# A change to a kernel

A Trainium2 kernel in raw Bass. Each change is traced through the code before it is run; then its result is given, and at the end why.

## The inputs

From the reference program:

~~~python
kernel_name = 'mk_adj_preln_d1_adj_r2_2b2e38'
_drawn_inputs = setup_inputs
def setup_inputs(seed: int=0):
    np.random.seed(seed)
    _w = jnp.asarray
    def _rec_inputs():
        import jax
        import jax.numpy as jnp
        _gk = jax.random.key(seed)
        x = -0.0002928 + 1 * jax.random.normal(jax.random.fold_in(_gk, 1), (4096, 256), jnp.float32)
        _a = jax.random.bernoulli(jax.random.fold_in(_gk, 2), 0.00390625, (4096, 4096))
        adj = _a.astype(jnp.int32)
        return (x, adj)
    x, adj = _rec_inputs()
    def _L0_gnn_setup():
        import jax, jax.numpy as jnp
        import numpy as np
        N = 4096
        IN_F = 256
        OUT_F = 256
        ALPHA = 0.2
        key = jax.random.key(seed)
        k1, k2, k3, k4, k5 = jax.random.split(key, 5)
        inp = jax.random.normal(k1, (N, IN_F), dtype=jnp.float32)
        adj = jax.random.randint(k2, (N, N), 0, 2, dtype=jnp.int32)
        W1 = jax.random.normal(k3, (IN_F, OUT_F), dtype=jnp.float32) * (1.0 / np.sqrt(IN_F))
        b1 = jnp.zeros((OUT_F,), dtype=jnp.float32)
        a = jax.random.normal(k4, (2 * OUT_F,), dtype=jnp.float32) * (1.0 / np.sqrt(2 * OUT_F))
        a1 = a[:OUT_F]
        a2 = a[OUT_F:]
        b2 = jnp.zeros((), dtype=jnp.float32)
        return {'inp': inp, 'adj': adj, 'W1': W1, 'b1': b1, 'a1': a1, 'a2': a2, 'b2': b2}
    _L0_gnn_all = _L0_gnn_setup()
    _L0_gnn_in = {k: v for k, v in _L0_gnn_all.items() if k in ('W1', 'b1', 'a1', 'a2', 'b2')}
    del _L0_gnn_all
    return {'x': x, 'adj': adj, 'L0_gnn_W1': _L0_gnn_in['W1'], 'L0_gnn_b1': _L0_gnn_in['b1'], 'L0_gnn_a1': _L0_gnn_in['a1'], 'L0_gnn_a2': _L0_gnn_in['a2'], 'L0_gnn_b2': _L0_gnn_in['b2']}
def setup_inputs(seed=0):
    import zlib
    import numpy as np
    out = dict(_drawn_inputs(seed))
    spreads = {'L0_gnn_b1': (0.0, 0.1)}
    factors = {}
    for name, (base, spread) in spreads.items():
        noise = np.random.default_rng([zlib.crc32(name.encode()), seed]).standard_normal(out[name].shape)
        drawn = base * np.exp(spread * noise) if base else spread * noise
        out[name] = jnp.asarray(drawn.astype(out[name].dtype))
    for name, factor in factors.items():
        out[name] = (out[name] * factor).astype(out[name].dtype)
    return out
~~~

## The kernel

This version passes the check below. Parts that the changes do not touch are left out, as marked.

~~~python
from contextlib import ExitStack
import concourse.bass as bass
from concourse import mybir
P = 128
N = 4096
F = 256
KC = F // P
TILES = N // P
BANKS = 8
CW = BANKS * P
CHUNKS = N // CW
PAIRS = TILES // 2
SLOTS = 4
# ... lines 14 to 27 stand in the diff
def source(r, c):
    return r * (2 * SLOTS) + 2 * c
def ahead(ic, r, c, k):
    if c + k < SLOTS:
        return ic, r, c + k
    if r is LAST_ROUND:
        return ic + 1, 0, c + k - SLOTS
    return ic, r + 1, c + k - SLOTS
def at_least(n, least):
    return not isinstance(n, int) or n >= least
def build(nc, adj_t, x, W1, vectors, out):
    fp32, fp32r, i32 = mybir.dt.float32, mybir.dt.float32r, mybir.dt.int32
    ALU, ACT, AX = mybir.AluOpType, mybir.ActivationFunctionType, mybir.AxisListType
# ... lines 41 to 44 left out
    with ctx:
        def sb(name, shape, dt=fp32):
            return ctx.enter_context(nc.sbuf_tensor(name, shape, dt))
        def over(name, shape, dt, host, skip=0):
            return nc.alloc_sbuf_tensor_at(name, shape, dt, offset=nc.lookup_mloc(host).addr + skip)
        def sem(name):
            return ctx.enter_context(nc.semaphore(name))
        hp_hi = sb("hp_hi", [P, TILES, HW], fp32r)
        hp_lo = sb("hp_lo", [P, TILES, HW], fp32r)
        h_raw = over("h_raw", [P, TILES, HW], fp32, hp_lo)
        R = sb("R", [P, N])
        adj_s = sb("adj_s", [P, SLOTS, 2, CW], i32)
        adj_w = adj_s[:, :, :, :].bitcast(fp32)
        w_hi = sb("w_hi", [P, SLOTS, 2, CW], fp32r)
        w_lo = sb("w_lo", [P, SLOTS, 2, CW], fp32r)
        y = sb("y", [P, BANKS, HW])
# ... lines 61 to 83 stand in the diff
        rstd = sb("rstd", [P, TILES])
        shift = sb("shift", [P, TILES])
        eps = sb("eps", [P, 1])
        ba = sb("ba", [P, 2])
        hs = sb("hs", [P, KC, GROUPS])
        hsum = sb("hsum", [P, KC])
        h_sum = sb("h_sum", [P, HW])
        h_tiny = sb("h_tiny", [P, HW], fp32r)
        ones64 = sb("ones64", [P, P], fp32r)
        gm = sb("gm", [P, 8])
        p = sb("p", [P, TILES])
# ... lines 95 to 101 stand in the diff
        ps = ctx.enter_context(nc.psum_tensor("ps", [P, BANKS, 512], fp32))
        H0 = 2
        T0 = (0, 6)
        RB = (1, 6)
        x_in = [sem(f"x_in{g}") for g in range(GROUPS)]
        w_in = sem("w_in")
        vec_in = sem("vec_in")
        adj_in = [sem(f"adj_in{s}") for s in range(SLOTS)]
        pool_c = sem("pool_c")
        pool_l = sem("pool_l")
        stat_ready = sem("stat_ready")
        rstd_ready = sem("rstd_ready")
# ... lines 114 to 126 stand in the diff
        hsum_ps = sem("hsum_ps")
        pmax_ready = sem("pmax_ready")
        pmaxT_ready = sem("pmaxT_ready")
        g1_ready = sem("g1_ready")
        g_ps = sem("g_ps")
        g_ready = sem("g_ready")
        c_ready = sem("c_ready")
        p_ready = sem("p_ready")
        u_ready = sem("u_ready")
        rT_ready = sem("rT_ready")
# ... lines 137 to 146 stand in the diff
        hp_first = sem("hp_first")
        hp_whole = sem("hp_whole")
        hp_pair = sem("hp_pair")
        hp_ready = sem("hp_ready")
        signed = sem("signed")
        masked = sem("masked")
        hi_ready = sem("hi_ready")
# ... lines 154 to 172 left out
        def _(sp):
            def load_nodes(g):
                sp.dma_start(x_s[:, g * GT:(g + 1) * GT, :], x_v[:, g * GT:(g + 1) * GT, :]).then_inc(x_in[g], 16)
            def load_adj(n, s):
                sp.dma_start(adj_s[:, s, :, :], adj_t[ds(n, 1), :, :, :].rearrange("a p s c -> p (a s) c"))\
                    .then_inc(adj_in[s], 16)
            def load_x(ic):
                sp.dma_start(o_s[:, :, :], x_v[:, ds(ic * BANKS, BANKS), :]).then_inc(xo_in, 16)
            def store(ic, hf):
# ... lines 182 to 199 stand in the diff
            def chunk(ic, first=False, last=False):
                for r in range(ROUNDS):
                    for s in range(SLOTS):
                        n = pair_no(ic, r, s)
                        if not (last and r == LAST_ROUND):
                            sp.wait_ge(lo_ready, n + 1)
                            load_adj(n + SLOTS, s)
                        if not first and r in (2, 3) and s == 0:
                            store(ic - 1, r - 2)
                        if not last and (r, s) == (3, 3):
                            if not first:
                                sp.wait_ge(stored, ic * 32)
                            load_x(ic)
                        if last and (r, s) == (3, 0):
                            sp.wait_ge(lo_ready, n + 1)
                            sp.dma_start(x_end, x_v[:, (CHUNKS - 1) * BANKS:CHUNKS * BANKS, :]).then_inc(x_end_in, 16)
            chunk(0, first=True)
            with sp.Fori(1, CHUNKS - 1) as ic:
                chunk(ic)
            chunk(CHUNKS - 1, last=True)
            for ib in range(BANKS):
                if ib < BANKS - 1:
                    sp.wait_ge(o_end, ib + 1)
                else:
                    sp.wait_ge(o_last, 1)
                sp.dma_start(out_v[:, (CHUNKS - 1) * BANKS + ib, :], x_end[:, ib, :]).then_inc(stored_end, 16)
            sp.wait_ge(stored, (CHUNKS - 1) * 32)
            sp.wait_ge(stored_end, BANKS * 16)
        @block.gpsimd
        def _(pool):
            pool.memset(ones[:, :], 1.0).then_inc(pool_c, 1)
            pool.memset(ident[:, :], 0.0).then_inc(pool_c, 1)
# ... lines 232 to 244 stand in the diff
                link(pool.tensor_tensor(mo[:, 2, :], st[:, :, 2], st[:, :, 5], ALU.add))
                pool.tensor_scalar(mean[:, g * GT:(g + 1) * GT], mo[:, 0, :], 0.5, None, ALU.mult)
                pool.tensor_tensor(mo[:, 3, :], mo[:, 1, :], mo[:, 1, :], ALU.mult)
                link(pool.tensor_scalar(mo[:, 2, :], mo[:, 2, :], 4.0 / F, None, ALU.mult))
                pool.tensor_tensor(var[:, g * GT:(g + 1) * GT], mo[:, 3, :], mo[:, 2, :], ALU.add).then_inc(var_ready, 1)
            def exponents(g):
                tiles = slice(g * GT, (g + 1) * GT)
                pool.wait_ge(h_kept, 2 * (g + 1))
# ... lines 253 to 265 stand in the diff
                pool.wait_ge(elu_end, ib + 1)
# ... lines 267 to 285 stand in the diff
                if g >= 2:
                    act.wait_ge(h_ready, 2 * (g - 1))
                for kc in range(KC):
                    act.wait_ge(tp_ready, KC * g + kc + 1)
                    act.activation(hnT[:, g % 2, kc, :], ps[:, T0[g % 2] + kc, :], ACT.Relu,
# ... lines 291 to 297 stand in the diff
            def high(ic, r, c):
                n = pair_no(ic, r, c)
                act.wait_ge(masked, n + 1)
                if at_least(n, SLOTS):
                    act.wait_ge(pe_done, n - SLOTS + 1)
# ... lines 303 to 335 stand in the diff
                for jb in range(2):
                    act.activation(hp_hi[:, jb, :], h_raw[:, jb, :], ACT.Copy, scale=u[:, jb:jb + 1]).then_inc(hp_tile, 1)
            def scale_h(r, c):
                for s in range(2):
                    rows = h_raw[:, ds(source(r, c) + s, 1), :]
                    last = act.activation(rows, rows, ACT.Copy, scale=u[:, ds(source(r, c) + s, 1)])
                last.then_inc(hp_whole, 1)
            def round_h(r, c):
                pair = ds(source(r, c), 2)
                act.wait_ge(hp_whole, pair_no(0, r, c))
                act.activation(hp_hi[:, pair, :], h_raw[:, pair, :], ACT.Copy).then_inc(hp_pair, 1)
            def evacuate(ic):
                act.wait_ge(summed, 2 * ic + 1)
                for ib in range(BANKS):
                    if ib < BANKS - 1:
                        act.wait_ge(bank_done, ic * (BANKS - 1) + ib + 1)
                    else:
                        act.wait_ge(pe_done, ic * PAIRS + PAIRS)
                    act.activation(y[:, ib, :], ps[:, ib, 0:HW], ACT.Copy).then_inc(evacuated, 1)
# ... lines 355 to 359 left out
            def round_of(ic, r, first, last):
                inner = r is not FIRST_ROUND and r is not LAST_ROUND
                for c in range(SLOTS):
                    if first and not (r is LAST_ROUND and c == SLOTS - 1):
                        round_h(*ahead(ic, r, c, 1)[1:])
                    if first and not (r is LAST_ROUND and c >= SLOTS - 2):
                        scale_h(*ahead(ic, r, c, 2)[1:])
                    if inner and c == 1 and not first:
                        act.wait_ge(y_ready, ic)
                        act.wait_ge(summed, (ic - 1) * 2 + r)
                    if not (first and r is FIRST_ROUND and c == 0):
                        high(ic, r, c)
                    if r is FIRST_ROUND and c == 0 and not first:
                        evacuate(ic - 1)
                    if not (last and r is LAST_ROUND and c >= SLOTS - 2):
                        sign(*ahead(ic, r, c, 2))
                    if inner and not first and c in (1, 2):
                        exp_y(ic - 1, r - 1, (2 * c - 2, 2 * c - 1))
            def chunk(ic, first=False, last=False):
                round_of(ic, FIRST_ROUND, first, last)
                with act.Fori(1, ROUNDS - 1) as r:
                    round_of(ic, r, first, last)
                round_of(ic, LAST_ROUND, first, last)
            act.wait_ge(ones_col, 1)
# ... lines 384 to 389 stand in the diff
            chunk(CHUNKS - 1, last=True)
            for ib in range(BANKS):
                act.wait_ge(rd_end, ib + 1)
# ... lines 393 to 456 stand in the diff
                            else:
                                pe.wait_ge(hp_ready, m)
                        hh = hp_hi[:, ds(2 * m + s, 1), :]
                        hl = hp_lo[:, ds(2 * m + s, 1), :]
# ... lines 461 to 470 stand in the diff
            def last_pairs(ic, m, b, first, n):
# ... lines 472 to 480 stand in the diff
                            hl = hp_lo[:, ds(2 * (m + k) + s, 1), :]
                            end = k == n - 1 and s == 1
                            pe.matmul(acc, w_hi[:, b + k, s, col], hh, start=False, stop=False)
                            pe.matmul(acc, w_hi[:, b + k, s, col], hl, start=False, stop=False)
                            last = pe.matmul(acc, w_lo[:, b + k, s, col], hh, start=False, stop=end)
                    if ib < BANKS - 1:
                        last.then_inc(bank_done, 1)
                last.then_inc(pe_done, n)
            def chunk(ic, first=False, tail=1):
                for b in range(SLOTS):
                    pair(ic, b, b, first, begin=b == 0)
                with pe.Fori(1, ROUNDS - 1) as r:
                    for b in range(SLOTS):
                        pair(ic, r * SLOTS + b, b, first)
# ... lines 495 to 504 stand in the diff
            chunk(CHUNKS - 1, tail=2)
        @block.vector
        def _(dve):
            links = [0]
            def link(ins):
                links[0] += 1
                ins.then_inc(dve_c, 1)
                dve.wait_ge(dve_c, links[0])
            dve.sem_inc(summed, 1)
            dve.memset(eps[:, :], EPS).then_inc(eps_ready, 1)
            def statistics(g):
# ... lines 516 to 538 stand in the diff
                                      b1x[:, :].unsqueeze(1).broadcast_to([P, GT // 2, HW]), ALU.add).then_inc(h_kept, 1)
            def weights():
                dve.wait_ge(w_in, 16)
                dve.wait_ge(vec_in, 16)
                dve.tensor_copy(b1x[:, 0:F], vec[:, 2 * F:3 * F])
                dve.memset(b1x[:, F:HW], 0.0)
                for kc in range(KC):
                    for a, dst in ((0, w1a1[:, kc:kc + 1]), (1, W1x[:, kc, F:F + 1])):
                        last = dve.tensor_tensor_reduce(out=junk[:, 2 * kc + a, :], in0=W1x[:, kc, 0:F], in1=vec[:, a * F:(a + 1) * F],
                                                        scale=1.0, scalar=0.0, op0=ALU.mult, op1=ALU.add, accum_out=dst)
                link(last)
# ... lines 550 to 559 stand in the diff
                                                    scalar=0.0, op0=ALU.mult, op1=ALU.add, accum_out=ba[:, a:a + 1])
                link(last)
                link(dve.tensor_tensor(gm[:, 6:7], ba[:, 0:1], ba[:, 1:2], ALU.add))
                dve.tensor_scalar(gm[:, 3:4], gm[:, 6:7], vec[:, 3 * F:3 * F + 1], 1 - SLOPE, ALU.add, ALU.mult).then_inc(g3_ready, 1)
            def mask(ic, r, c):
                n = pair_no(ic, r, c)
                dve.wait_ge(signed, n + 1)
                for s in range(2):
                    sgn = adj_w[:, c, s, :]
                    last = dve.scalar_tensor_tensor(sgn, R[:, ds(ic * CW, CW)], p[:, ds(source(r, c) + s, 1)], sgn,
                                                    ALU.max, ALU.mult)
                last.then_inc(masked, 1)
            def low(ic, r, c):
                n = pair_no(ic, r, c)
                dve.wait_ge(hi_ready, n + 1)
                if at_least(n, SLOTS):
                    dve.wait_ge(pe_done, n - SLOTS + 1)
# ... lines 577 to 632 stand in the diff
            def output(ic, hf):
                k = ic * 2 + hf
                dve.wait_ge(e_ready, (k + 1) * HALF)
                dve.tensor_scalar(e_s[:, :, :], e_s[:, :, :], 1.0, -1.0, ALU.min, ALU.add).then_inc(dve_y, 1)
                dve.wait_ge(dve_y, k + 1)
                for j in range(HALF):
                    ib = hf * HALF + j
                    last = dve.scalar_tensor_tensor(e_s[:, j, :].unsqueeze(1), y[:, ds(ib, 1), 0:F], rden[:, ds(ib, 1)],
                                                    e_s[:, j, :].unsqueeze(1), ALU.mult, ALU.max)
# ... lines 642 to 644 left out
                o = o_s[:, ds(hf * HALF, HALF), :]
                dve.tensor_tensor(o, e_s[:, :, :], o, ALU.add).then_inc(summed, 1)
            def low_h(r, c):
                pair = ds(source(r, c), 2)
                dve.wait_ge(hp_pair, pair_no(0, r, c))
                dve.tensor_tensor(hp_lo[:, pair, :], h_raw[:, pair, :], hp_hi[:, pair, :].bitcast(fp32), ALU.subtract)\
                    .then_inc(hp_ready, 1)
            def round_of(ic, r, first, last):
# ... lines 653 to 663 stand in the diff
                        output(ic - 1, r - 1)
                    if first and r is LAST_ROUND and c == 0:
# ... lines 666 to 671 stand in the diff
            for jb in range(2):
# ... lines 673 to 679 stand in the diff
            chunk(CHUNKS - 1, last=True)
            def begin_end(ib):
                if ib < BANKS - 1:
                    dve.wait_ge(bank_done, (CHUNKS - 1) * (BANKS - 1) + ib + 1)
                else:
                    dve.wait_ge(pe_done, CHUNKS * PAIRS)
                dve.reciprocal(rden[:, ib:ib + 1], ps[:, ib, F:F + 1]).then_inc(rd_end, 1)
# ... lines 687 to 689 left out
            for ib in range(BANKS):
                if ib + 1 < BANKS:
                    begin_end(ib + 1)
                e = e_end[:, ib, 0:F]
                dve.wait_ge(e_end_ready, ib + 1)
                dve.tensor_scalar(e, e, 1.0, -1.0, ALU.min, ALU.add).then_inc(em_end, 1)
                dve.wait_ge(em_end, ib + 1)
                dve.scalar_tensor_tensor(e, ps[:, ib, 0:F], rden[:, ib:ib + 1], e, ALU.mult, ALU.max).then_inc(elu_end, 1)
                if ib == BANKS - 1:
                    o = x_end[:, ib, :]
                    dve.wait_ge(elu_end, BANKS)
                    dve.tensor_tensor(o, e, o, ALU.add).then_inc(o_last, 1)
def kernel(x, adj, L0_gnn_W1, L0_gnn_b1, L0_gnn_a1, L0_gnn_a2, L0_gnn_b2):
# ... lines 703 to 705 left out
    tiles = np.asarray(adj).reshape(CHUNKS, CW, PAIRS, 2, P).transpose(0, 2, 4, 3, 1)
# ... lines 707 to 719 left out
~~~

## The check

Each version is built for the chip and then run in the instruction-level simulator with its race detector on. The run must end, and the outputs must be finite and agree with the reference within bounds. A version can fail by a data race, a semaphore race, a deadlock, NaN or inf, wrong values, a read of memory that it has not written, or a refusal by the build. The simulator fills memory that was never written with NaN and refuses most reads of bytes that still belong to an earlier tile.

## Change 1, to the kernel above

~~~diff
--- before.py
+++ after.py
@@ -14,14 +14,19 @@
 ROUNDS = PAIRS // SLOTS
 GT = 4
 GROUPS = TILES // GT
-HALF_T = TILES // 2
+NORM_ACT = 3
+AGG = 2
+WARM = 18
+XN = 4
+R_CUT = CW // P
+R_PART = ((0, R_CUT), (R_CUT, TILES))
 HW = F + 2
 EPS = 1e-5
 SLOPE = 0.2
 TOP = 70.0
 HALF = 4
 TINY = 2.0 ** -100
-EARLY = 6 * GT
+EARLY = 4 * GT
 FIRST_ROUND, LAST_ROUND = 0, ROUNDS - 1
 def pair_no(ic, r, c):
     return ic * PAIRS + r * SLOTS + c
@@ -61,23 +66,21 @@
         e_s = sb("e_s", [P, HALF, F])
         o_s = sb("o_s", [P, BANKS, F])
         x_s = over("x_s", [P, TILES, F], fp32, w_lo)
-        xn = over("xn", [P, 2, GT, F], fp32, w_hi, 2 * 2 * CW * 4)
-        hnT = over("hnT", [P, 2, KC, GT * P], fp32r, w_hi, 3 * 2 * CW * 4)
-        hnT_lo = over("hnT_lo", [P, 2, KC, GT * P], fp32r, w_hi, 2 * CW * 4)
+        xn = over("xn", [P, XN, GT, F], fp32, w_hi, 2 * CW * 4)
+        hnT = over("hnT", [P, 2, KC, GT * P], fp32, w_hi, 3 * 2 * CW * 4)
         junk = over("junk", [P, 6, F], fp32, y)
         hsrep = over("hsrep", [P, KC, P], fp32, o_s)
         vec = over("vec", [P, 3 * F + 1], fp32, o_s, KC * P * 4)
-        W_lo = over("W_lo", [P, KC, HW], fp32r, o_s, KC * P * 4 + (3 * F + 8) * 4)
         W1x = over("W1x", [P, KC, HW], fp32, y, 6 * F * 4)
         x_end = adj_w[:, 0, :, :].rearrange("p s (b f) -> p (s b) f", f=F)
         e_end = y
-        W_hi = sb("W_hi", [P, KC, HW], fp32r)
         b1x = sb("b1x", [P, HW])
         w1a1 = sb("w1a1", [P, KC])
         ident = sb("ident", [P, P])
         ones = sb("ones", [P, P])
         stats = sb("stats", [P, GROUPS, GT, 6])
         mom = sb("mom", [P, GROUPS, 4, GT])
+        agg = sb("agg", [P, AGG, GT, 2])
         mean = sb("mean", [P, TILES])
         var = sb("var", [P, TILES])
         std = sb("std", [P, TILES])
@@ -95,7 +98,7 @@
         u = sb("u", [P, TILES])
         s2 = sb("s2", [P, TILES])
         cr = sb("cr", [P, TILES])
-        r_row = [sb(f"r_row{k}", [HALF_T, P]) for k in range(2)]
+        r_row = [sb(f"r_row{k}", [b - a, P]) for k, (a, b) in enumerate(R_PART)]
         r_rows = nc.dram_tensor("r_rows", (TILES, P), fp32, kind="Internal").ap()
         cp = sb("cp", [P, TILES])
         rden = sb("rden", [P, BANKS])
@@ -114,13 +117,13 @@
         w1x_ready = sem("w1x_ready")
         g3_ready = sem("g3_ready")
         dve_c = sem("dve_c")
-        const_ready = sem("const_ready")
         var_ready = sem("var_ready")
+        agg_ready = sem("agg_ready")
         std_ready = sem("std_ready")
         xn_act = sem("xn_act")
+        xn_dve = sem("xn_dve")
         tp_ready = sem("tp_ready")
         hn_ready = sem("hn_ready")
-        hn_lo_ready = sem("hn_lo_ready")
         h_ready = sem("h_ready")
         h_kept = sem("h_kept")
         hsrep_ready = sem("hsrep_ready")
@@ -137,10 +140,14 @@
         r_ready = sem("r_ready")
         r_out = sem("r_out")
         R_in = sem("R_in")
+        s2_kept = sem("s2_kept")
+        cr_end = sem("cr_end")
+        hsum_kept = sem("hsum_kept")
         ones_col = sem("ones_col")
         tiny_ready = sem("tiny_ready")
         prep_done = sem("prep_done")
         eps_ready = sem("eps_ready")
+        h_sum_set = sem("h_sum_set")
         hp_tile = sem("hp_tile")
         dve_y = sem("dve_y")
         dve_o = sem("dve_o")
@@ -182,18 +189,21 @@
                 sp.wait_ge(summed, ic * 2 + hf + 2)
                 sp.dma_start(out_v[:, ds(ic * BANKS + hf * HALF, HALF), :], o_s[:, hf * HALF:(hf + 1) * HALF, :])\
                     .then_inc(stored, 16)
-            for g in range(GROUPS):
+            load_nodes(0)
+            sp.dma_start(W1x[:, :, 0:F], W1.rearrange("(c p) f -> p c f", p=P)).then_inc(w_in, 16)
+            sp.dma_start(vec[:, :], vectors.partition_broadcast(P)).then_inc(vec_in, 16)
+            for g in range(1, GROUPS):
                 load_nodes(g)
-                if g == 3:
-                    load_adj(0, 0)
+            load_adj(0, 0)
             for s in range(1, SLOTS):
                 load_adj(s, s)
             def spread(k):
-                tiles = slice(k * HALF_T, (k + 1) * HALF_T)
+                a, b = R_PART[k]
+                tiles = slice(a, b)
                 sp.wait_ge(r_ready, k + 1)
                 sp.dma_start(r_rows[tiles, :], r_row[k][:, :]).then_inc(r_out, 16)
                 sp.wait_ge(r_out, (k + 1) * 16)
-                sp.dma_start(R[:, k * HALF_T * P:(k + 1) * HALF_T * P],
+                sp.dma_start(R[:, a * P:b * P],
                              r_rows[tiles, :].rearrange("t p -> (t p)").partition_broadcast(P)).then_inc(R_in, 16)
             spread(0)
             spread(1)
@@ -232,13 +242,16 @@
             pool.wait_ge(pool_c, 2)
             pool.affine_select(out=ident[:, :], in_=ident[:, :], compare_op=ALU.not_equal, fill=1.0, base=0,
                                pattern=[[-1, P]], channel_multiplier=1).then_inc(pool_c, 1)
+            pool.memset(ones64[:, :].bitcast(fp32), 1.0 / 64).then_inc(h_sum_set, 1)
+            pool.memset(h_sum[:, F:F + 1], float(N)).then_inc(h_sum_set, 1)
+            pool.memset(h_sum[:, F + 1:HW], 0.0).then_inc(h_sum_set, 1)
             links = [0]
             def link(ins):
                 links[0] += 1
                 ins.then_inc(pool_l, 1)
                 pool.wait_ge(pool_l, links[0])
             def moments(g):
-                pool.wait_ge(stat_ready, g + 1)
+                pool.wait_ge(stat_ready, g - AGG + 1)
                 st, mo = stats[:, g, :, :], mom[:, g, :, :]
                 pool.tensor_tensor(mo[:, 0, :], st[:, :, 1], st[:, :, 4], ALU.add)
                 pool.tensor_tensor(mo[:, 1, :], st[:, :, 1], st[:, :, 4], ALU.subtract)
@@ -253,13 +266,16 @@
                 pool.tensor_scalar(cr[:, tiles], h_raw[:, tiles, F + 1], gm[:, 3:4], TOP, ALU.add, ALU.min)
                 pool.tensor_copy(s2[:, tiles], h_raw[:, tiles, F])
                 pool.tensor_scalar(cp[:, tiles], h_raw[:, tiles, F], -(1 - SLOPE), TOP, ALU.mult, ALU.min).then_inc(c_ready, 1)
-            for g in range(4):
+            for g in range(AGG, 5):
                 moments(g)
             pool.wait_ge(g3_ready, 1)
-            for g in range(GROUPS):
-                if g + 4 < GROUPS:
-                    moments(g + 4)
+            for g in range(GROUPS - 1):
+                if g + 5 < GROUPS:
+                    moments(g + 5)
                 exponents(g)
+            tiles = slice((GROUPS - 1) * GT, GROUPS * GT)
+            pool.wait_ge(s2_kept, 1)
+            pool.tensor_scalar(cp[:, tiles], s2[:, tiles], -(1 - SLOPE), TOP, ALU.mult, ALU.min).then_inc(c_ready, 1)
             pool.wait_ge(x_end_in, 16)
             for ib in range(BANKS - 1):
                 o = x_end[:, ib, :]
@@ -267,19 +283,20 @@
                 pool.tensor_tensor(o, e_end[:, ib, 0:F], o, ALU.add).then_inc(o_end, 1)
         @block.scalar
         def _(act):
-            act.dma_start(W1x[:, :, 0:F], W1.rearrange("(c p) f -> p c f", p=P)).then_inc(w_in, 16)
-            act.dma_start(vec[:, :], vectors.partition_broadcast(P)).then_inc(vec_in, 16)
+            def root_agg(g):
+                act.wait_ge(agg_ready, GT * (g + 1))
+                act.activation(std[:, g * GT:(g + 1) * GT], agg[:, g, :, 1], ACT.Sqrt, bias=eps[:, 0:1]).then_inc(std_ready, 1)
             def root(g):
-                act.wait_ge(var_ready, g + 1)
+                act.wait_ge(var_ready, g - AGG + 1)
                 act.activation(std[:, g * GT:(g + 1) * GT], var[:, g * GT:(g + 1) * GT], ACT.Sqrt,
                                scale=0.25, bias=eps[:, 0:1]).then_inc(std_ready, 1)
             def normalise(g):
                 act.wait_ge(rstd_ready, g + 1)
-                if g >= 2:
-                    act.wait_ge(tp_ready, KC * (g - 1))
-                for t in range(GT):
+                if g >= XN:
+                    act.wait_ge(tp_ready, KC * (g - XN + 1))
+                for t in range(NORM_ACT - (g < AGG)):
                     tile = g * GT + t
-                    last = act.activation(xn[:, g % 2, t, :], x_s[:, tile, :], ACT.Identity,
+                    last = act.activation(xn[:, g % XN, t, :], x_s[:, tile, :], ACT.Identity,
                                           scale=rstd[:, tile:tile + 1], bias=shift[:, tile:tile + 1])
                 last.then_inc(xn_act, 1)
             def relu_T(g):
@@ -291,7 +308,7 @@
                                    accum_out=hs[:, kc, g:g + 1]).then_inc(hn_ready, 1)
             def exp_r(k):
                 act.wait_ge(rT_ready, k + 1)
-                act.activation(r_row[k][:, :], ps[0:HALF_T, RB[k], 0:P], ACT.Exp).then_inc(r_ready, 1)
+                act.activation(r_row[k][:, :], ps[0:R_PART[k][1] - R_PART[k][0], RB[k], 0:P], ACT.Exp).then_inc(r_ready, 1)
             def sign(ic, r, c):
                 act.wait_ge(adj_in[c], (ic * ROUNDS + r + 1) * 16)
                 act.activation(adj_w[:, c, :, :], adj_s[:, c, :, :], ACT.Sign).then_inc(signed, 1)
@@ -303,33 +320,35 @@
                 act.activation(w_hi[:, c, :, :], adj_w[:, c, :, :], ACT.Relu).then_inc(hi_ready, 1)
             act.preload_act_table(ACT.Sqrt)
             act.wait_ge(eps_ready, 1)
-            root(0)
+            root_agg(0)
             normalise(0)
-            root(1)
+            relu_T(0)
+            root_agg(1)
             normalise(1)
-            relu_T(0)
-            sign(0, 0, 0)
-            for g in range(GROUPS):
+            relu_T(1)
+            root(2)
+            normalise(2)
+            root(3)
+            relu_T(2)
+            normalise(3)
+            root(4)
+            for g in range(2, GROUPS):
+                if g + 2 < GROUPS:
+                    normalise(g + 2)
                 if g == 5:
                     exp_r(0)
+                    act.wait_ge(c_ready, EARLY // GT)
+                    act.activation(p[:, 0:EARLY], cp[:, 0:EARLY], ACT.Exp).then_inc(p_ready, 1)
                 if g + 1 < GROUPS:
                     relu_T(g + 1)
-                if g == 0:
-                    root(2)
-                if g + 2 < GROUPS:
-                    normalise(g + 2)
                 if g + 3 < GROUPS:
                     root(g + 3)
+                if g == 3:
+                    sign(0, 0, 0)
                 if g == 6:
-                    act.wait_ge(c_ready, EARLY // GT)
-                    act.activation(p[:, 0:EARLY], cp[:, 0:EARLY], ACT.Exp).then_inc(p_ready, 1)
-                if g == 7:
+                    sign(0, 0, 1)
                     high(0, 0, 0)
-                if g == 2:
-                    sign(0, 0, 1)
             exp_r(1)
-            act.wait_ge(c_ready, GROUPS)
-            act.activation(p[:, EARLY:TILES], cp[:, EARLY:TILES], ACT.Exp).then_inc(p_ready, 1)
             act.wait_ge(g_ready, 1)
             act.activation(u[:, :], s2[:, :], ACT.Exp, bias=gm[:, 4:5]).then_inc(u_ready, 1)
             def hp_begin():
@@ -384,6 +403,9 @@
             act.wait_ge(u_ready, 1)
             hp_begin()
             scale_h(0, 1)
+            act.wait_ge(c_ready, GROUPS)
+            act.activation(p[:, EARLY:TILES], cp[:, EARLY:TILES], ACT.Exp).then_inc(p_ready, 1)
+            act.wait_ge(ones_col, 2)
             chunk(0, first=True)
             with act.Fori(1, CHUNKS - 1) as ic:
                 chunk(ic)
@@ -393,64 +415,79 @@
                 act.activation(e_end[:, ib, 0:F], ps[:, ib, 0:F], ACT.Exp, scale=rden[:, ib:ib + 1]).then_inc(e_end_ready, 1)
         @block.tensor
         def _(pe):
-            def transposes(g, u):
+            def keep_warm(n):
+                for _ in range(n):
+                    pe.matmul(ps[:, H0 + GT - 1, 0:P], ones[:, :], ones[:, :], start=True, stop=True)
+            def transposes(g):
                 pe.wait_ge(xn_act, g + 1)
+                pe.wait_ge(xn_dve, g + 1)
                 for kc in range(KC):
-                    if at_least(g, 2):
-                        pe.wait_ge(hn_lo_ready, (g - 2) * KC + kc + 1)
+                    if g >= 2:
+                        pe.wait_ge(hn_ready, (g - 2) * KC + kc + 1)
                     for t in range(GT):
-                        last = pe.transpose(ps[:, T0[u] + kc, t * P:(t + 1) * P], xn[:, u, t, kc * P:(kc + 1) * P],
+                        last = pe.transpose(ps[:, T0[g % 2] + kc, t * P:(t + 1) * P], xn[:, g % XN, t, kc * P:(kc + 1) * P],
                                             ident[:, :])
                     last.then_inc(tp_ready, 1)
-            def project(g, u):
-                pe.wait_ge(hn_lo_ready, g * KC + KC)
+            def project(g):
+                pe.wait_ge(hn_ready, g * KC + KC)
                 for t in range(GT):
-                    if at_least(g, 1) and t % (GT // 2) == 0:
+                    if g >= 1 and t % (GT // 2) == 0:
                         pe.wait_ge(h_kept, 2 * g - 1 + t // (GT // 2))
                     acc, node = ps[:, H0 + t, 0:HW], slice(t * P, (t + 1) * P)
                     for kc in range(KC):
-                        pe.matmul(acc, hnT[:, u, kc, node], W_hi[:, kc, :], start=kc == 0, stop=False)
-                        pe.matmul(acc, hnT[:, u, kc, node], W_lo[:, kc, :], start=False, stop=False)
-                        last = pe.matmul(acc, hnT_lo[:, u, kc, node], W_hi[:, kc, :], start=False, stop=kc == KC - 1)
+                        last = pe.matmul(acc, hnT[:, g % 2, kc, node], W1x[:, kc, :], start=kc == 0, stop=kc == KC - 1)
                     if t % (GT // 2) == GT // 2 - 1:
                         last.then_inc(h_ready, 1)
+            def turn_r(k):
+                a, b = R_PART[k]
+                pe.transpose(ps[0:b - a, RB[k], 0:P], cr[:, a:b], ident[:, :]).then_inc(rT_ready, 1)
             pe.wait_ge(pool_c, 3)
-            transposes(0, 0)
-            pe.wait_ge(const_ready, 1)
-            transposes(1, 1)
-            project(0, 0)
-            transposes(2, 0)
-            project(1, 1)
-            transposes(3, 1)
-            project(2, 0)
-            def turn_r(k):
-                pe.wait_ge(c_ready, (k + 1) * HALF_T // GT)
-                pe.transpose(ps[0:HALF_T, RB[k], 0:P], cr[:, k * HALF_T:(k + 1) * HALF_T], ident[:, :]).then_inc(rT_ready, 1)
-            for k in range(2, GROUPS // 2):
-                transposes(2 * k, 0)
-                project(2 * k - 1, 1)
-                transposes(2 * k + 1, 1)
-                project(2 * k, 0)
-                if k == 2:
+            keep_warm(WARM)
+            transposes(0)
+            pe.wait_ge(w1x_ready, 1)
+            project(0)
+            transposes(1)
+            project(1)
+            transposes(2)
+            for g in range(2, GROUPS):
+                if g + 1 < GROUPS:
+                    transposes(g + 1)
+                if g == 4:
+                    pe.wait_ge(c_ready, R_CUT // GT)
                     turn_r(0)
+                project(g)
+                if g == 4:
                     pe.wait_ge(r_ready, 1)
-            project(GROUPS - 1, 1)
             pe.wait_ge(hsrep_ready, 1)
             for kc in range(KC):
                 last = pe.matmul(ps[:, 0, 0:F], hsrep[:, kc, :], W1x[:, kc, 0:F], start=kc == 0, stop=kc == KC - 1)
             last.then_inc(hsum_ps, 1)
             pe.wait_ge(pmax_ready, 1)
             pe.transpose(ps[0:1, 1, 0:P], gm[:, 0:1], ident[:, :]).then_inc(pmaxT_ready, 1)
+            pe.wait_ge(cr_end, 1)
             turn_r(1)
             pe.wait_ge(g1_ready, 1)
             pe.matmul(ps[:, H0, 0:1], ones[0:1, 0:P], gm[0:1, 1:2], start=True, stop=True).then_inc(g_ps, 1)
-            def start_sum(ib):
-                pe.matmul(ps[:, ib, 0:HW], ones64[:, :], h_tiny[:, :], start=True, stop=False)
+            def add_tiny(ib):
+                pe.matmul(ps[:, ib, 0:HW], ones64[:, :], h_tiny[:, :], start=False, stop=False)
+            def first_tile():
+                pe.wait_ge(hi_ready, 1)
+                pe.wait_ge(hp_tile, 1)
+                pe.wait_ge(hsum_kept, 1)
+                pe.wait_ge(r_ready, 2)
+                for ib in range(BANKS):
+                    pe.matmul(ps[:, ib, 0:HW], w_hi[:, 0, 0, ib * P:(ib + 1) * P], hp_hi[:, 0, :], start=True, stop=False)
+                pe.wait_ge(hp_first, 1)
+                for ib in range(BANKS):
+                    pe.matmul(ps[:, ib, 0:HW], w_hi[:, 0, 0, ib * P:(ib + 1) * P], hp_lo[:, 0, :], start=False, stop=False)
             def pair(ic, m, b, first, begin=False):
                 n = ic * PAIRS + m
                 for part, w in ((0, w_hi), (1, w_lo)):
                     pe.wait_ge((hi_ready, lo_ready)[part], n + 1)
                     for s in range(2):
+                        if first and begin and part == 0 and s == 0:
+                            first_tile()
+                            continue
                         if first and part == 0:
                             if begin:
                                 pe.wait_ge(hp_first, s + 1)
@@ -461,10 +498,10 @@
                         for ib in range(BANKS):
                             acc = ps[:, ib, 0:HW].unsqueeze(1)
                             block_w = w[:, b, s, ib * P:(ib + 1) * P]
-                            if begin and part == 0 and s == 0 and not first:
+                            fresh = begin and part == 0 and s == 0
+                            if fresh:
                                 pe.wait_ge(evacuated, (ic - 1) * BANKS + ib + 1)
-                                start_sum(ib)
-                            last = pe.matmul(acc, block_w, hh, start=False, stop=False)
+                            last = pe.matmul(acc, block_w, hh, start=fresh, stop=False)
                             if part == 0:
                                 pe.matmul(acc, block_w, hl, start=False, stop=False)
                 last.then_inc(pe_done, 1)
@@ -472,9 +509,11 @@
                 pe.wait_ge(lo_ready, ic * PAIRS + m + n)
                 if first:
                     pe.wait_ge(hp_ready, m + n - 1)
+                    pe.wait_ge(prep_done, 1)
                 for ib in range(BANKS):
                     acc = ps[:, ib, 0:HW].unsqueeze(1)
                     col = slice(ib * P, (ib + 1) * P)
+                    add_tiny(ib)
                     for k in range(n):
                         for s in range(2):
                             hh = hp_hi[:, ds(2 * (m + k) + s, 1), :]
@@ -495,10 +534,6 @@
                 for b in range(SLOTS - tail):
                     pair(ic, PAIRS - SLOTS + b, b, first)
                 last_pairs(ic, PAIRS - tail, SLOTS - tail, first, tail)
-            pe.wait_ge(prep_done, 1)
-            pe.wait_ge(r_ready, 2)
-            for ib in range(BANKS):
-                start_sum(ib)
             chunk(0, first=True)
             with pe.Fori(1, CHUNKS - 1) as ic:
                 chunk(ic)
@@ -516,23 +551,31 @@
                 dve.wait_ge(x_in[g], 16)
                 for t in range(GT):
                     last = dve.bn_stats(stats[:, g, t, :], x_s[:, g * GT + t, :])
-                last.then_inc(stat_ready, 1)
+                if g >= AGG:
+                    last.then_inc(stat_ready, 1)
+                else:
+                    link(last)
+            def aggregate(g):
+                for t in range(GT):
+                    dve.bn_aggr(agg[:, g, t, :], stats[:, g, t, :]).then_inc(agg_ready, 1)
             def invert(g):
                 tiles = slice(g * GT, (g + 1) * GT)
+                centre = agg[:, g, :, 0] if g < AGG else mean[:, tiles]
                 dve.wait_ge(std_ready, g + 1)
                 link(dve.reciprocal(rstd[:, tiles], std[:, tiles]))
-                dve.scalar_tensor_tensor(shift[:, tiles], mean[:, tiles], -1.0, rstd[:, tiles], ALU.mult, ALU.mult)\
+                dve.scalar_tensor_tensor(shift[:, tiles], centre, -1.0, rstd[:, tiles], ALU.mult, ALU.mult)\
                     .then_inc(rstd_ready, 1)
-            def low_T(g):
-                if g >= 2:
-                    dve.wait_ge(h_ready, 2 * (g - 1))
-                for kc in range(KC):
-                    dve.wait_ge(hn_ready, KC * g + kc + 1)
-                    dve.scalar_tensor_tensor(hnT_lo[:, g % 2, kc, :], ps[:, T0[g % 2] + kc, :], 0.0,
-                                             hnT[:, g % 2, kc, :].bitcast(fp32), ALU.max, ALU.subtract)\
-                        .then_inc(hn_lo_ready, 1)
-            def keep_h(g):
-                for hf in range(2):
+            def normalise(g):
+                if g >= XN:
+                    dve.wait_ge(tp_ready, KC * (g - XN + 1))
+                for t in range(NORM_ACT - (g < AGG), GT):
+                    tile = g * GT + t
+                    centre = agg[:, g, t, 0:1] if g < AGG else mean[:, tile:tile + 1]
+                    last = dve.tensor_scalar(xn[:, g % XN, t, :], x_s[:, tile, :], centre,
+                                             rstd[:, tile:tile + 1], ALU.subtract, ALU.mult)
+                last.then_inc(xn_dve, 1)
+            def keep_h(g, halves=(0, 1)):
+                for hf in halves:
                     dve.wait_ge(h_ready, 2 * g + hf + 1)
                     t0 = hf * GT // 2
                     dve.tensor_tensor(h_raw[:, g * GT + t0:g * GT + t0 + GT // 2, :], ps[:, H0 + t0:H0 + t0 + GT // 2, 0:HW],
@@ -550,10 +593,6 @@
                 for kc in range(KC):
                     last = dve.tensor_scalar(W1x[:, kc, F + 1:HW], w1a1[:, kc:kc + 1], 1 - SLOPE, None, ALU.mult)
                 last.then_inc(w1x_ready, 1)
-            def split_weights():
-                dve.wait_ge(w1x_ready, 1)
-                link(dve.tensor_copy(W_hi[:, :, :], W1x[:, :, :]))
-                dve.tensor_tensor(W_lo[:, :, :], W1x[:, :, :], W_hi[:, :, :].bitcast(fp32), ALU.subtract).then_inc(const_ready, 1)
             def scalars():
                 for a in range(2):
                     last = dve.tensor_tensor_reduce(out=junk[:, 4 + a, :], in0=vec[:, 2 * F:3 * F], in1=vec[:, a * F:(a + 1) * F], scale=1.0,
@@ -577,56 +616,67 @@
                 dve.scalar_tensor_tensor(w_lo[:, c, :, :], adj_w[:, c, :, :], 0.0, w_hi[:, c, :, :].bitcast(fp32),
                                          ALU.max, ALU.subtract).then_inc(lo_ready, 1)
             statistics(0)
+            aggregate(0)
+            invert(0)
+            normalise(0)
+            weights()
             statistics(1)
-            invert(0)
-            weights()
+            aggregate(1)
             invert(1)
-            split_weights()
-            low_T(0)
+            normalise(1)
             statistics(2)
+            keep_h(0)
+            statistics(3)
+            invert(2)
+            normalise(2)
+            statistics(4)
+            invert(3)
+            normalise(3)
+            keep_h(1)
             scalars()
-            statistics(3)
-            for g in range(GROUPS):
-                if 0 < g < GROUPS - 2:
+            for g in range(2, GROUPS - 1):
+                if g + 2 < GROUPS:
                     invert(g + 2)
-                if g + 1 < GROUPS:
-                    low_T(g + 1)
-                if g == 0:
-                    invert(2)
-                if g + 4 < GROUPS:
-                    statistics(g + 4)
-                if g == 4:
-                    dve.wait_ge(pool_c, 3)
-                    dve.memset(h_sum[:, F:F + 1], float(N))
-                    link(dve.memset(h_sum[:, F + 1:HW], 0.0))
-                    dve.tensor_scalar(ones64[:, :], ones[:, :], 1.0 / 64, None, ALU.mult)
-                if g == 7:
-                    dve.wait_ge(hn_ready, GROUPS * KC)
-                    link(dve.reduce_sum(hsum[:, :], hs[:, :, :], AX.X))
-                    for kc in range(KC):
-                        last = dve.tensor_scalar(hsrep[:, kc, :], ones[:, :], hsum[:, kc:kc + 1], None, ALU.mult)
-                    last.then_inc(hsrep_ready, 1)
+                    normalise(g + 2)
+                if g + 3 < GROUPS:
+                    statistics(g + 3)
+                keep_h(g)
+                if g == 5:
                     dve.wait_ge(p_ready, 1)
                     dve.wait_ge(R_in, 16)
                     mask(0, 0, 0)
-                keep_h(g)
+            dve.wait_ge(hn_ready, GROUPS * KC)
+            link(dve.reduce_sum(hsum[:, :], hs[:, :, :], AX.X))
+            for kc in range(KC):
+                last = dve.tensor_scalar(hsrep[:, kc, :], ones[:, :], hsum[:, kc:kc + 1], None, ALU.mult)
+            last.then_inc(hsrep_ready, 1)
+            end = slice((GROUPS - 1) * GT, TILES)
+            early = slice(0, (GROUPS - 1) * GT)
+            dve.wait_ge(c_ready, GROUPS - 1)
+            dve.memset(h_raw[:, early, F], 1.0)
+            dve.memset(h_raw[:, early, F + 1], 0.0).then_inc(ones_col, 1)
+            dve.wait_ge(h_ready, 2 * GROUPS)
+            dve.tensor_copy(s2[:, end], ps[:, H0:H0 + GT, F]).then_inc(s2_kept, 1)
+            dve.tensor_scalar(cr[:, end], ps[:, H0:H0 + GT, F + 1], gm[:, 3:4], TOP, ALU.add, ALU.min).then_inc(cr_end, 1)
+            dve.wait_ge(s2_kept, 1)
+            dve.reduce_max(gm[:, 0:1], s2[:, :], AX.X).then_inc(pmax_ready, 1)
+            dve.wait_ge(pmaxT_ready, 1)
+            dve.reduce_max(gm[0:1, 1:2], ps[0:1, 1, 0:P], AX.X, negate=True).then_inc(g1_ready, 1)
+            dve.wait_ge(g_ps, 1)
+            dve.tensor_copy(gm[:, 4:5], ps[:, H0, 0:1]).then_inc(g_ready, 1)
+            dve.wait_ge(hsum_ps, 1)
+            dve.scalar_tensor_tensor(h_sum[:, 0:F], b1x[:, 0:F], float(N), ps[:, 0, 0:F], ALU.mult, ALU.add).then_inc(hsum_kept, 1)
+            keep_h(GROUPS - 1)
             dve.wait_ge(h_kept, 2 * GROUPS)
-            dve.reduce_max(gm[:, 0:1], h_raw[:, :, F], AX.X).then_inc(pmax_ready, 1)
-            dve.wait_ge(pmaxT_ready, 1)
-            dve.reduce_max(gm[0:1, 1:2], ps[0:1, 1, 0:P], AX.X).then_inc(g1_ready, 1)
-            dve.wait_ge(c_ready, GROUPS)
-            dve.wait_ge(pmax_ready, 1)
-            dve.memset(h_raw[:, :, F], 1.0)
-            dve.memset(h_raw[:, :, F + 1], 0.0).then_inc(ones_col, 1)
-            dve.wait_ge(hsum_ps, 1)
-            link(dve.scalar_tensor_tensor(h_sum[:, 0:F], b1x[:, 0:F], float(N), ps[:, 0, 0:F], ALU.mult, ALU.add))
-            dve.wait_ge(g_ps, 1)
-            dve.tensor_scalar(gm[:, 4:5], ps[:, H0, 0:1], -1.0, None, ALU.mult).then_inc(g_ready, 1)
-            dve.tensor_scalar(h_tiny[:, :], h_sum[:, :], TINY, None, ALU.mult).then_inc(tiny_ready, 1)
-            rest = slice(P // 2, P)
-            dve.wait_ge(tiny_ready, 1)
-            dve.scalar_tensor_tensor(h_tiny[rest, :], h_sum[rest, :], TINY, h_tiny[rest, :].bitcast(fp32),
-                                     ALU.mult, ALU.subtract).then_inc(prep_done, 1)
+            dve.memset(h_raw[:, end, F], 1.0)
+            dve.memset(h_raw[:, end, F + 1], 0.0).then_inc(ones_col, 1)
+            def tiny():
+                dve.wait_ge(h_sum_set, 3)
+                dve.tensor_scalar(h_tiny[:, :], h_sum[:, :], TINY, None, ALU.mult).then_inc(tiny_ready, 1)
+                rest = slice(P // 2, P)
+                dve.wait_ge(tiny_ready, 1)
+                dve.scalar_tensor_tensor(h_tiny[rest, :], h_sum[rest, :], TINY, h_tiny[rest, :].bitcast(fp32),
+                                         ALU.mult, ALU.subtract).then_inc(prep_done, 1)
             def invert_y(ic):
                 dve.wait_ge(evacuated, ic * BANKS + BANKS)
                 dve.reciprocal(rden[:, :], y[:, :, F]).then_inc(y_ready, 1)
@@ -653,11 +703,16 @@
                 inner = r is not FIRST_ROUND and r is not LAST_ROUND
                 for c in range(SLOTS):
                     end = last and r is LAST_ROUND
-                    if not (end and c == SLOTS - 1):
+                    begin = first and r is FIRST_ROUND and c == 0
+                    if not (end and c == SLOTS - 1) and not begin:
                         mask(*ahead(ic, r, c, 1))
                     low(ic, r, c)
+                    if begin:
+                        mask(*ahead(ic, r, c, 1))
                     if first and not (r is LAST_ROUND and c == SLOTS - 1):
                         low_h(*ahead(ic, r, c, 1)[1:])
+                    if first and r is FIRST_ROUND and c == 2:
+                        tiny()
                     if r is FIRST_ROUND and c == 3 and not first:
                         invert_y(ic - 1)
                     if inner and c == 3 and not first:
@@ -666,6 +721,8 @@
                         dve.wait_ge(R_in, 32)
             def chunk(ic, first=False, last=False):
                 round_of(ic, FIRST_ROUND, first, last)
+                if first:
+                    dve.wait_ge(p_ready, 2)
                 with dve.Fori(1, ROUNDS - 1) as r:
                     round_of(ic, r, first, last)
                 round_of(ic, LAST_ROUND, first, last)
@@ -673,7 +730,6 @@
                 dve.wait_ge(hp_tile, jb + 1)
                 dve.scalar_tensor_tensor(hp_lo[:, jb, :], h_raw[:, jb, :], u[:, jb:jb + 1], hp_hi[:, jb, :].bitcast(fp32),
                                          ALU.mult, ALU.subtract).then_inc(hp_first, 1)
-            dve.wait_ge(p_ready, 2)
             chunk(0, first=True)
             with dve.Fori(1, CHUNKS - 1) as ic:
                 chunk(ic)
~~~

### Trace

1. Hunks in order.
- Constants: `R_PART` = (0,8),(8,32), `XN = 4`, `AGG = 2`, `EARLY` = 16 tiles.
- Buffers: `xn` has four slots over `w_hi` slots 1 and 2, `hnT` is fp32 over slot 3, `agg` is new, and the split weights go. `r_row` has 8 and 24 rows.
- Semaphores: `agg_ready`, `xn_dve`, `s2_kept`, `cr_end`, `hsum_kept`, `h_sum_set` come; `const_ready`, `hn_lo_ready` go.
- SP: the W1 and vector loads move here, and `spread` follows `R_PART`.
- Pool: memsets of `ones64` and `h_sum`, moments for g>=2, exponents for g<7, and the last `cp` from `s2`.
- ScalarE: `root_agg`, three or two tiles of each normalise, a new order, and the second `p` moved after `scale_h(0, 1)`.
- PE: `keep_warm` on bank 5, plain fp32 projection, `turn_r(0)` moved before `project(4)`, `first_tile`, and `add_tiny` at the chunk end.
- VectorE: `aggregate`, `normalise`, a rewritten tail with `keep_h(GROUPS - 1)` late, `tiny()` in round 0, and the mask after low at the first step.

2. Overlays. One `w_hi` slot is 2*1024*4 = 8192 bytes. `xn` is 4*4*256*4 = 16384 bytes at 8192, so slots 1 and 2. `hnT` is 2*2*512*4 = 8192 bytes at 24576, so slot 3. `high(0, 0, 0)` writes slot 0 only. Slot 1 is written after `relu_T(7)`, whose `tp_ready` wait covers the last `xn` read. This closes.

3. First groups. `root_agg(0)` waits `agg_ready` 4, which `aggregate(0)` gives after `link(last)`. `bn_aggr` writes mean and variance, and `Sqrt` with bias eps and no 0.25 suits that. `xn_act` and `xn_dve` each rise once per group: ScalarE takes tiles 0-1 for g<2 and 0-2 later, VectorE the rest. All four tiles are covered. `keep_warm` reads `ones` after `pool_c` 3 and writes bank 5, which `project(0)` restarts with `start`. Closed.

4. `xn` reuse. `normalise(4)` on both engines waits `tp_ready` 2*(4-4+1) = 2, the transposes of group 0. `normalise(7)` waits 8, group 3. Right.

5. `turn_r(0)`. It writes `ps[0:8, 1, 0:128]`. Bank 1 is also `T0[0] + 1`, where `transposes(4)` put its kc=1 result for `relu_T(4)` to read. Is that read over? At g == 4 PE runs `transposes(5)`, which waits `hn_ready` (5-2)*2+2 = 8, i.e. `relu_T(3)`. It also waits `xn_act` 6 and `xn_dve` 6. ScalarE's `normalise(5)` is issued before `relu_T(4)` in its g=3 trip, so `xn_act` 6 does not cover that read. `xn_dve` 6 rests on `root(5)`, from the g=2 trip, also earlier.

6. The remaining wait is `pe.wait_ge(c_ready, 2)`. Pool reaches it after `moments(6)`, which waits `stat_ready` 5, and after `h_kept` 4. `statistics(6)` follows VectorE's `normalise(5)` and `keep_h(2)`; neither needs `relu_T(4)`. The wait that would cover it, `hn_ready` 10, stands in `project(4)`, now issued after `turn_r(0)`. The removed code issued `turn_r(0)` after project of group 4. So the PE write and the ScalarE read of bank 1, partitions 0-7, are unordered. The Trainium skill's PSUM page also says that a TensorE write and a ScalarE read of the same bank and quadrant at once is a collision.

7. Deadlock there? `exp_r(0)` follows ScalarE's `normalise(7)`, which needs `invert(7)` on VectorE in its g=5 trip, after `keep_h(4)`. That needs `project(4)`, which PE issues before waiting `r_ready` 1. `p` waits `c_ready` 4, reached with `h_kept` 8. No cycle.

8. Range of R and p. `R_in` 16 covers columns 0-1023, all of chunk 0. `p` 0-15 covers round 0 (tiles 0-7) and its mask ahead (8-9); `p_ready` 2 is waited before the loop. Closed.

9. VectorE tail. The order is `s2`, `cr` from PSUM, the max, the wait on `g_ps`, the copy from `ps[:, H0, 0:1]`, `hsum_kept`, then `keep_h(7)`. Does anything touch banks 2-5 before `keep_h(7)` reads them? PE issues `pe.matmul(ps[:, H0, 0:1], ones..., gm[0:1, 1:2], start=True, stop=True)` after `g1_ready`. That replaces column 0 of bank 2. VectorE waits `g_ps` and only later runs `keep_h(7)`, whose first half reads `ps[:, 2:4, 0:258]`. Column 0 of tile 28 is then -max plus bias instead of h. This is ordered but wrong on every schedule: feature 0 of 128 nodes is spoiled.

10. `first_tile`. Its waits are `hi_ready` 1, `hp_tile` 1, `hsum_kept` 1, `r_ready` 2. Then it writes all eight banks with `start=True`, columns 0-257. Is `keep_h(7)` ordered before it? `hsum_kept` is incremented just before `keep_h(GROUPS - 1)`. `hp_tile` 1 comes from `hp_begin`, behind `u_ready`, which rests on `g_ready`, earlier still on VectorE. A `hi_ready` of 1 comes from `high(0, 0, 0)`. `r_ready` 2 rests on `cr_end`. The first wait on a later VectorE result, `hp_first`, comes after the eight starting matmuls. No wait on `h_kept` 16 or `ones_col` 2 stands on PE. So PE writes of banks 2-5 and VectorE reads of the same bytes are unordered.

11. Would they meet in time? After `hsum_kept` VectorE still runs two adds of 516 elements from PSUM. ScalarE, free since `g_ready`, needs one 32-column Exp and one 258-column copy before `hp_tile` 1. An overlap is likely, so this is not merely a formal gap.

12. The rest. `add_tiny` with `start=False` adds onto bits set by the chunk's first matmuls, and `prep_done` is waited in the first chunk's end. The s2 maximum uses Pool's tiles after `c_ready` 7. `negate=True` gives -max, which the ones matmul broadcasts. These hold.

13. Weighing. Three faults stand: bank 1 between `turn_r(0)` and `relu_T(4)`, banks 2-5 between `first_tile` and `keep_h(7)`, and the spoiled column 0. The two unordered pairs are met during the run, before outputs are compared, and the race detector watches them. The forecast is a data race in PSUM, with wrong values behind it.

Verdict before the run: it fails with a data race (chance of passing: 4 in 100).

### Result

The version failed with a data race.

~~~text
PsumBankConflict: PSUM bank conflict (core 0): PE WRITE(ps) and the earlier Activation READ(ps) both use PSUM bank 1, partitions 0-31, and nothing orders them: the earlier instruction is Activation instruction #32 and engine PE is only synchronized with Activation instructions through #30.
Prior Instruction I-519 : ACT Activation wait:S[tp_ready]>=10 out=[dt.float32@hnT_52_set+512:[[2048, 128], [1, 512]], dt.float32@hs_set+12:[[16, 128], [1, 1]]] in=[dt.float32@ps_set+512:[[4096, 128], [1, 512]], 0, 1, 0] func=ActivationFunctionType.Relu  update:S[hn_ready]++1
Current Instruction I-1389 :  PE Matmult wait:S[c_ready]>=2 out=[dt.float32@ps_set+512:[[4096, 8], [1, 128]]] in=[dt.float32@ident_set:[[128, 128], [1, 128]], dt.float32@cr_set:[[32, 128], [1, 8]]] start_tensor_calc=True stop_tensor_calc=True is_transpose=True tile_size=(128, 32) tile_position=(0, 0)  update:S[rT_ready]++1
~~~

## Trying a fix

Step 6 found this fault: PE's write is `turn_r(0)` behind `c_ready` 2, and Activation #32 is the kc=1 read of `relu_T(4)`, whose `hn_ready` increment makes 10. PE had covered Activation only through #30. Steps 9 and 10 name two further PSUM faults, mended too.

~~~diff
--- before.py
+++ after.py
@@ -454,4 +454,5 @@
                     transposes(g + 1)
                 if g == 4:
+                    pe.wait_ge(hn_ready, KC * (g + 1))
                     pe.wait_ge(c_ready, R_CUT // GT)
                     turn_r(0)
@@ -468,5 +469,5 @@
             turn_r(1)
             pe.wait_ge(g1_ready, 1)
-            pe.matmul(ps[:, H0, 0:1], ones[0:1, 0:P], gm[0:1, 1:2], start=True, stop=True).then_inc(g_ps, 1)
+            pe.matmul(ps[:, T0[1] + 1, 0:1], ones[0:1, 0:P], gm[0:1, 1:2], start=True, stop=True).then_inc(g_ps, 1)
             def add_tiny(ib):
                 pe.matmul(ps[:, ib, 0:HW], ones64[:, :], h_tiny[:, :], start=False, stop=False)
@@ -475,4 +476,5 @@
                 pe.wait_ge(hp_tile, 1)
                 pe.wait_ge(hsum_kept, 1)
+                pe.wait_ge(h_kept, 2 * GROUPS)
                 pe.wait_ge(r_ready, 2)
                 for ib in range(BANKS):
@@ -664,5 +666,5 @@
             dve.reduce_max(gm[0:1, 1:2], ps[0:1, 1, 0:P], AX.X, negate=True).then_inc(g1_ready, 1)
             dve.wait_ge(g_ps, 1)
-            dve.tensor_copy(gm[:, 4:5], ps[:, H0, 0:1]).then_inc(g_ready, 1)
+            dve.tensor_copy(gm[:, 4:5], ps[:, T0[1] + 1, 0:1]).then_inc(g_ready, 1)
             dve.wait_ge(hsum_ps, 1)
             dve.scalar_tensor_tensor(h_sum[:, 0:F], b1x[:, 0:F], float(N), ps[:, 0, 0:F], ALU.mult, ALU.add).then_inc(hsum_kept, 1)
~~~

`hn_ready` 10 comes from `relu_T(4)`, issued without needing `turn_r(0)`, and `project(4)` waits for it anyway. Bank 7 is free once `project(7)` has waited `hn_ready` 16, so tile 28 stays whole. `h_kept` 16 holds `first_tile` until `keep_h(7)` has read banks 2-5, and that read needs only `h_ready`. No cycle appears. What remains is a hidden ordering gap or a numerical bound of the new fp32 projection; a pass is likely. Chance of passing: 83 in 100.

The patched version passed the check.

The pass confirms that the four edits together satisfy the check; the patched version was not run on a chip. The patch cures the fault with a real ordering. No run tested the bank 7 move or the `h_kept` wait alone. The read in `keep_h(7)` needs more than `h_ready`: it stands on VectorE behind waits such as `pmaxT_ready`, `g_ps` and `hsum_ps`. PE gives these three before `first_tile`, so there is still no cycle. That wait also holds back the starting matmuls of banks 0 and 1, which `keep_h(7)` never reads. Placed inside the loop before bank 2, it would keep that overlap.

## Why change 1 failed

A wait orders a PSUM write after a read only if the count it waits for cannot be reached before that read is done, through the reader's own increment or one ordered after it, and a wait issued after the write comes too late; this follows from the code and the message. Before the change `turn_r(0)` followed `project(2 * k, 0)` with k = 2, which had already waited `hn_lo_ready` 10, VectorE's later step on the same bank.

The Trainium skill's PSUM page adds that in such a collision the reader mostly gets wrong data. On a chip the values that `relu_T(4)` reads could be wrong if the two overlap; whether they would meet in time was not tested.

The trace in hindsight. The forecast was right. Steps 5 and 6 decided it, and the message confirms the pair.

Steps 9 and 10 named two further faults, which the message does not reach. The patched version has neither: it moves the broadcast to bank 7 and waits `h_kept` 16 in `first_tile`. Its pass agrees with both steps, but neither failure was run by itself.

Step 11's overlap in time is an estimate. Step 13 left the order of the two races open; the result shows that the bank 1 pair is reported first.

To carry over. When a write into reused memory, such as a PSUM bank, is moved ahead of a block on its engine, check whether the wait covering the last reader sits inside that block, and list which earlier waits on that engine still reach that reader, directly or through another engine.
